# A change to a kernel

A Trainium2 kernel in raw Bass. Each change is traced through the code before it is run; then its result is given, and at the end why.

## The inputs

From the reference program:

~~~python
kernel_name = 'mk_flamingo_gated_d2_seqx_r4_a01b9a'
~~~

The reference program's inputs, by name, type and shape:

~~~text
x: float32 [4, 512, 256]
ctx_1024: float32 [4, 512, 256]
mask_BxS2_bf1: bool [4, 512]
mask_Bx1xSxS2_if1: int32 [4, 1, 512, 512]
g_xattn: float32 [2]
g_ffn: float32 [2]
L0_xattn_Wq: float32 [256, 256]
L0_xattn_bq: float32 [256]
L0_xattn_Wk: float32 [256, 256]
L0_xattn_bk: float32 [256]
L0_xattn_Wv: float32 [256, 256]
L0_xattn_bv: float32 [256]
L0_xattn_Wp: float32 [256, 256]
L0_xattn_bp: float32 [256]
L0_ffn_w1: float32 [1024, 256]
L0_ffn_b1: float32 [1024]
L0_ffn_w2: float32 [256, 1024]
L0_ffn_b2: float32 [256]
L1_xattn_W_q: float32 [256, 256]
L1_xattn_b_q: float32 [256]
L1_xattn_W_k: float32 [256, 256]
L1_xattn_b_k: float32 [256]
L1_xattn_W_v: float32 [256, 256]
L1_xattn_b_v: float32 [256]
L1_xattn_W_o: float32 [256, 256]
L1_xattn_b_o: float32 [256]
L1_ffn_w_router: float32 [8, 256]
L1_ffn_w1_stack: float32 [8, 256, 256]
L1_ffn_w2_stack: float32 [8, 256, 256]
L1_ffn_ws1: float32 [512, 256]
L1_ffn_ws2: float32 [256, 512]
~~~

## The kernel

This version passes the check below. Parts that the changes do not touch are left out, as marked.

~~~python
from contextlib import ExitStack
import numpy as np
import concourse.bass as bass
from concourse import mybir
F32 = mybir.dt.float32
F32R = mybir.dt.float32r
BF16 = mybir.dt.bfloat16
I32 = mybir.dt.int32
U32 = mybir.dt.uint32
U16 = mybir.dt.uint16
U8 = mybir.dt.uint8
ALU = mybir.AluOpType
ACT = mybir.ActivationFunctionType
AX = mybir.AxisListType
P = 128
B, S, D = 4, 512, 256
HEADS, HD = 16, 16
NT = S // P
KT = D // P
HID = 1024
HT = HID // P
EXPERTS, EF, SF = 8, 256, 512
SHARED = SF // EF
UNITS = SHARED + EXPERTS
UT = EF // P
EPS = 1e-5
BIG = 1e30
LOWEST = -3e38
SCALE = HD ** -0.5
VW = HD + 1
PARTS = 6 * HD
MAX_K = PARTS + 1
ST_K = MAX_K + 3
Q_PART = [0, 1, 2, 0, 1, 0]
K_PART = [0, 0, 0, 1, 1, 2]
# ... lines 36 to 91 stand in the diff
    with ctx:
        def sb(name, shape, dt=F32):
            return ctx.enter_context(nc.sbuf_tensor(name, shape, dt))
        def sem(name):
            return ctx.enter_context(nc.semaphore(name))
        x = sb("x_tok", [P, B * NT, D])
        xn = sb("xn", [P, NT, D])
        v_tmp = sb("v_tmp", [P, 2, D])
        upd = v_tmp
        junk = v_tmp[:, 0, :].bitcast(BF16)
# ... lines 102 to 104 left out
        ones_f = sb("ones_f", [P, HEADS])
# ... lines 106 to 108 left out
        key_on = sb("key_on", [P, B * NT])
        tok_gate = sb("tok_gate", [P, B * NT])
        stats = sb("stats", [P, NT, 6])
        mv = sb("mv", [P, NT, 2])
        nw = sb("nw", [P, 4, NT])
# ... lines 114 to 124 left out
        with ExitStack() as stack:
            def over(name, shape, dt=F32):
                return stack.enter_context(nc.sbuf_tensor(name, shape, dt))
# ... lines 128 to 136 left out
        with ExitStack() as stack:
            def over(name, shape, dt=F32):
                return stack.enter_context(nc.sbuf_tensor(name, shape, dt))
# ... lines 140 to 147 left out
        with ExitStack() as stack:
            def over(name, shape, dt=F32):
                return stack.enter_context(nc.sbuf_tensor(name, shape, dt))
# ... lines 151 to 154 left out
        bv_bc = sb("bv_bc", [P, D])
        bo_bc = sb("bo_bc", [P, D])
        tables = sb("tables", [P, 2, S])
        cos_t, sin_t = tables[:, 0, :], tables[:, 1, :]
        any_bc, any_big = tables[:, 0, :], tables[:, 1, :]
# ... lines 160 to 165 left out
        rotated = sb("rotated", [P, S])
# ... lines 167 to 170 left out
        rot_tmp = m_stage[:, 0, :].bitcast(F32)
# ... lines 172 to 174 left out
        with ExitStack() as stack:
            def over(name, shape, dt=F32):
                return stack.enter_context(nc.sbuf_tensor(name, shape, dt))
# ... lines 178 to 180 left out
        probs = sb("probs", [P, 2, 4, S])
        values = sb("values", [P, 2, NT, HEADS, VW])
# ... lines 183 to 190 left out
        ps = ctx.enter_context(nc.psum_tensor("ps", [P, 8, S], F32))
        ST_BANK, MAX_BANK, PV_BANK, A_BANK, B_BANK = (0, 1, 2), (3, 4), 5, 6, 7
        x_in = [sem(f"x_in{n}") for n in range(B)]
        const_in = sem("const_in")
        w_in = sem("w_in")
        const_ok = sem("const_ok")
        gate_ok = sem("gate_ok")
        chain = sem("dve_chain")
        ln_done = sem("ln_done")
# ... lines 200 to 205 stand in the diff
        slot_in = [[sem(f"slot_in{i}{h}") for h in range(2)] for i in range(2)]
        maxrow_in = [sem(f"maxrow_in{i}") for i in range(2)]
        maskrow = sem("maskrow")
        mrow_in = sem("mrow_in")
        max_filled, max_drained = sem("max_filled"), sem("max_drained")
        st_filled, exp_done = sem("st_filled"), sem("exp_done")
        pv_done, heads_out = sem("pv_done"), sem("heads_out")
        v_ready = sem("v_ready")
        m_split = sem("m_split")
        key_ok = sem("key_ok")
        x_upd = sem("x_upd")
        mstage_in = sem("mstage_in")
        m_stage_free = sem("m_stage_free")
        rows_in = sem("rows_in")
        out_done = sem("out_done")
        m_ready = sem("m_ready")
        plans = [[(l, *e) for e in plan_layer(masked=l == 1)] for l in range(2)]
        plan = plans[0] + plans[1]
        a_order = {e: j + 1 for j, e in enumerate(e for e in plan if e[1] in ("T", "J", "OF"))}
        b_order = {e: j + 1 for j, e in enumerate(e for e in plan if e[1] in ("R", "V", "M", "OT", "OP") or e[1:4:2] == ("C", 4))}
        A_END, B_END = [], []
        for l in range(2):
            A_END.append(max(v for e, v in a_order.items() if e[0] == l))
            B_END.append(max(v for e, v in b_order.items() if e[0] == l))
# ... lines 230 to 235 stand in the diff
            "t_hi", "t_drained",
            "u_filled",
            "u_drained",
# ... lines 239 to 243 left out
        units_in = [sem(f"units_in{j}") for j in range(UNITS // 2)]
# ... lines 245 to 255 left out
        U_BANK, D_BANK, T_BANK, R_BANK = (0, 1, 2, 3), (4, 5), 6, 7
        block = ctx.enter_context(nc.Block())
        @block.sync
        def _(sp):
# ... lines 260 to 272 left out
            def ctx_k_load(l, n):
                if batch(l, n):
                    pl, pn = divmod(batch(l, n) - 1, B)
                    sp.wait_ge(a_filled, a_order[(pl, "J", pn, 1)])
                load_ctx(ctx_k, n, ctxk_in)
# ... lines 278 to 282 left out
            def mask_load(n, j):
# ... lines 284 to 287 left out
                src = d["mask_q"] if j < 2 else d["mask_k"]
# ... lines 289 to 293 left out
            def fill_slot(g, half):
# ... lines 295 to 301 left out
                for item, operand, order in ((half, k_op, K_PART), (2 + half, q_op, Q_PART)):
                    sp.wait_ge(spill[item], 16 * (g + 1))
                    src = scratch[ITEMS * g + item]
# ... lines 305 to 332 left out
            for l in range(2):
# ... lines 334 to 337 left out
                load(q_op[PARTS:MAX_K, :, :, :].bitcast(U16), d["ones_row"][0:1], rows_in)
                load(k_op[PARTS:ST_K, :, :, :].bitcast(U16), d["ones_row"], rows_in)
                sp.wait_ge(rows_in, 32 * (l + 1))
# ... lines 341 to 349 stand in the diff
                        mask_load(n + (k == 3), (k + 1) % 4)
                    if kind == "D":
                        spill_parts(g, k)
                    if kind == "F":
                        fill_slot(g, k)
                    if kind == "M":
                        fill_max_rows(g, k)
                    if kind == "V" and k == 1 and n + 1 < B:
                        ctx_v_load(l, n + 1)
                sp.wait_ge(st_filled, 64 * B * (l + 1))
# ... lines 360 to 371 left out
            with sp.Fori(0, B) as n:
                sp.wait_ge(ff[1]["d_drained"], 1 + n * 2 * UNITS + 2 * UNITS)
                sp.dma_start(out[bass.ds(n, 1), :, :].rearrange("a (t p) n -> p (a t) n", p=P),
                             x[:, bass.ds(n * NT, NT), :]).then_inc(out_done, 16)
            sp.wait_ge(out_done, 16 * B)
        @block.gpsimd
        def _(pool):
            count_from_one(pool, "pool")
            pool.memset(ones_b[:, :], 1.0).then_inc(const_ok, 1)
            pool.memset(ones_f[:, :], 1.0).then_inc(const_ok, 1)
            pool.wait_ge(const_in, 16 * CONSTS)
            pool.tensor_copy(ident_b[:, :], ident[:, :]).then_inc(const_ok, 1)
            def attention(l):
# ... lines 385 to 390 stand in the diff
                        if item:
                            pool.wait_ge(mid_done, item)
                            pool.wait_ge(split_done, item)
                        pool.tensor_tensor(rest[:, :], src, parts[:, k, 0, :], ALU.subtract).then_inc(rest_done, 1)
                    if kind == "D":
                        pool.wait_ge(mid_done, item + 1)
                        pool.wait_ge(rest_done, item + 1)
                        pool.tensor_tensor(parts[:, k, 2, :], rest[:, :], parts[:, k, 1, :],
                                           ALU.subtract).then_inc(split_done, 1)
# ... lines 400 to 430 left out
        def _(act):
# ... lines 432 to 434 left out
            def attention(l):
                for e in plans[l]:
                    _, kind, n, k = e
                    g = batch(l, n)
                    if kind == "T":
                        act.wait_ge(a_filled, a_order[e])
                        act.copy(xnT[:, k, :], ps[:, A_BANK, :]).then_inc(a_drained, 1)
                    if kind == "J":
                        act.wait_ge(a_filled, a_order[e])
                        if g:
# ... lines 445 to 459 stand in the diff
                            pl, pn = divmod((4 * g + k - 2) // 4, B)
                            act.wait_ge(b_filled, b_order[(pl, "OT", pn, (k - 2) % 4)])
                        act.copy(o_heads[:, k % 2, :], ps[:, PV_BANK, :]).then_inc(heads_out, 1)
                    if kind == "OF":
                        act.wait_ge(a_filled, a_order[e])
                        if g:
                            pl, pn = divmod(g - 1, B)
                            act.wait_ge(b_filled, b_order[(pl, "OP", pn, 1)])
                        act.copy(o_feat[:, k, :], ps[:, A_BANK, :]).then_inc(a_drained, 1)
# ... lines 469 to 472 left out
            def gelu(n):
                s = ff[0]
                for t in range(HT):
                    act.wait_ge(s["u_filled"], n * HT + t + 1)
                    act.wait_ge(s["h_lo"], 1 + n * HT + max(0, t - 3))
                    act.activation(raw0[:, t % 4, :], ps[:, U_BANK[t % 4], :], ACT.Gelu, bias=b1_col[:, t:t + 1],
                                   scale=alpha1[:, t:t + 1]).then_inc(s["u_drained"], 1)
# ... lines 480 to 505 left out
            def rectify(n, e):
                for t in range(UT):
                    o = UT * e + t
                    act.wait_ge(s["u_filled"], n * UNITS * UT + o + 1)
                    act.wait_ge(s["h_lo"], 1 + n * UNITS * UT + max(0, o - 3))
                    act.activation(raw1[:, o % 4, :], ps[:, U_BANK[o % 4], :], ACT.Relu).then_inc(s["u_drained"], 1)
            def high_parts(n, e):
                for t in range(UT):
                    o = UT * e + t
                    act.wait_ge(s["squared"], n * UNITS * UT + o + 1)
                    if t == 0:
                        act.wait_ge(s["d_filled"], 1 + n * 2 * UNITS + max(0, 2 * (e - 1)))
                    act.copy(hid1[:, 0, e % 2, t, :], raw1[:, o % 4, :]).then_inc(s["h_hi"], 1)
            def second_weight(n):
# ... lines 520 to 531 stand in the diff
                experts(n, False)
            experts(B - 1, True)
        @block.tensor
        def _(pe):
            def bank_a(e):
                if a_order[e] > 1:
                    pe.wait_ge(a_drained, a_order[e] - 1)
                return ps[:, A_BANK, :]
            def bank_b(e):
# ... lines 541 to 548 stand in the diff
                if o >= 2:
                    pe.wait_ge(max_drained, o - 1)
                pe.matmul(ps[:, MAX_BANK[o % 2], :], q_op[0:MAX_K, sl, s, qt * P:(qt + 1) * P],
                          k_op[0:MAX_K, sl, s, :], start=True, stop=True).then_inc(max_filled, 1)
            def scores(l, g, s, j):
                o, sl, h, kt = 64 * g + 4 * s + j, g % 2, 4 * (s // 4) + j, s % 4
                if kt == 0 and j == 0:
                    mg = 4 * g + s // 4
                    pe.wait_ge(maxrow_in[mg % 2], 48 * (mg // 2 + 1))
                    if l and s == 0:
                        pe.wait_ge(m_ready, g - B + 1)
                if o >= 3:
                    pe.wait_ge(exp_done, o - 2)
                mm = pe.matmul(ps[:, ST_BANK[o % 3], :], k_op[0:ST_K, sl, h, kt * P:(kt + 1) * P],
                               q_op[0:ST_K, sl, h, :], start=True, stop=(l == 0))
                if l:
                    mm = pe.matmul(ps[:, ST_BANK[o % 3], :], ident_b[:, :], m_add_k[:, g % 3, kt, :],
                                   start=False, stop=True)
                mm.then_inc(st_filled, 1)
            def value_product(g, s):
                G, kt = STEPS * g + s, s % 4
                if s == 0:
                    pe.wait_ge(v_ready, g + 1)
                pe.wait_ge(exp_done, 4 * G + 4)
                if kt == 0 and G:
                    pe.wait_ge(heads_out, G // 4)
                for j in range(4):
                    mm = pe.matmul(ps[32 * j:32 * j + VW, PV_BANK, :], values[:, g % 2, kt, 4 * (s // 4) + j, :],
                                   probs[:, G % 2, j, :], start=(kt == 0), stop=(kt == 3))
                mm.then_inc(pv_done, 1)
            def attention(l):
                for e in plans[l]:
                    _, kind, n, k = e
# ... lines 582 to 594 left out
                    if kind == "J":
# ... lines 596 to 599 left out
                        if k == 2:
                            pe.wait_ge(a_drained, a_order[(l, "T", n, 1)])
                        src, w, ft = (xnT if k >= 2 else ctx_k), 1 - k // 2, k % 2
                        for c in range(KT):
                            mm = pe.matmul(bank, w_att[:, w, c, ft * P:(ft + 1) * P], src[:, c, :],
                                           start=(c == 0), stop=(c == KT - 1))
                        mm.then_inc(a_filled, 1)
                    if kind == "R":
                        bank = bank_b(e)
# ... lines 609 to 616 stand in the diff
                        pe.transpose(bank[0:4 * NT, 0:P], max_q[:, 16 * k:16 * k + 16], ident[:, :]).then_inc(b_filled, 1)
                    if kind == "V":
                        bank = bank_b(e)
                        pe.wait_ge(ctxv_in, 16 * (g + 1))
                        for t in range(2):
                            tok = (2 * k + t) * P
                            for c in range(KT):
# ... lines 624 to 647 stand in the diff
                        bank = bank_b(e)
                        pe.wait_ge(heads_out, 4 * g + k + 1)
# ... lines 650 to 653 left out
                    if kind == "OF":
                        bank = bank_a(e)
                        pe.wait_ge(b_drained, b_order[(l, "OT", n, 3)])
# ... lines 657 to 739 left out
            def up1(n, e):
                pe.wait_ge(s["w_lo"], e + 1)
                for t in range(UT):
                    o = UT * e + t
                    pe.wait_ge(s["u_drained"], 1 + n * UNITS * UT + max(0, o - 3))
                    for c in range(KT):
                        for j, (a, b) in enumerate(HI_LO):
                            w = we[:, e, a, 0, c * EF + t * P:c * EF + (t + 1) * P]
                            mm = pe.matmul(ps[:, U_BANK[o % 4], :], w, (xT_hi1, xT_lo1)[b][:, c, :],
                                           start=(c == 0 and j == 0), stop=(c == KT - 1 and j == 2))
                    mm.then_inc(s["u_filled"], 1)
            def down1(n, e):
                pe.wait_ge(s["h_lo"], 1 + n * UNITS * UT + UT * (e + 1))
                for half in range(2):
                    pe.wait_ge(s["d_drained"], 1 + n * 2 * UNITS + max(0, 2 * e + half - 1))
                    for t in range(2):
                        tok = (2 * half + t) * P
                        for c in range(UT):
                            for j, (a, b) in enumerate(HI_LO):
                                mm = pe.matmul(ps[:, D_BANK[half], t * D:(t + 1) * D], hid1[:, b, e % 2, c, tok:tok + P],
                                               we[:, e, a, 1, c * D:(c + 1) * D],
                                               start=(c == 0 and j == 0), stop=(c == UT - 1 and j == 2))
                    mm.then_inc(s["d_filled"], 1)
            tokens(s, 0)
            pe.wait_ge(s["w_in"], 16)
# ... lines 765 to 777 stand in the diff
        @block.vector
        def _(dve):
            links = [0]
            def link(ins):
                links[0] += 1
                ins.then_inc(chain, 1)
# ... lines 784 to 844 stand in the diff
                        dve.tensor_copy(parts[:, k, 1, :], rest[:, :]).then_inc(mid_done, 1)
# ... lines 846 to 856 stand in the diff
                        if mg >= 2:
                            dve.wait_ge(maxrow_in[mg % 2], 48 * (mg // 2))
                        dve.tensor_scalar(m_rest[:, 0, :], ps[0:4 * NT, B_BANK, 0:P], -1.0, None,
                                          ALU.mult).then_inc(b_drained, 1)
                        dve.wait_ge(b_drained, b_order[e])
                        part = m_parts[:, mg % 2, :, :]
                        link(dve.tensor_copy(part[:, 0, :], m_rest[:, 0, :]))
                        link(dve.tensor_tensor(m_rest[:, 1, :], m_rest[:, 0, :], part[:, 0, :], ALU.subtract))
                        link(dve.tensor_copy(part[:, 1, :], m_rest[:, 1, :]))
                        dve.tensor_tensor(part[:, 2, :], m_rest[:, 1, :], part[:, 1, :],
                                          ALU.subtract).then_inc(m_split, 1)
                        dve.wait_ge(m_split, mg + 1)
                    if kind == "V":
# ... lines 870 to 891 stand in the diff
                            pl, pn = divmod(g - 1, B)
                            dve.wait_ge(a_filled, a_order[(pl, "OF", pn, 1)])
                        heads = ps[:, B_BANK, :].rearrange("p (t j c) -> p t j c", t=NT, j=4)
                        link(dve.reciprocal(rec[:, :, :].unsqueeze(3), heads[:, :, :, HD:HD + 1]))
                        dve.tensor_tensor(o_tok[:, :, 64 * k:64 * k + 64].rearrange("p t (j c) -> p t j c", j=4),
                                          heads[:, :, :, 0:HD], rec[:, :, :].unsqueeze(3).to_broadcast([P, NT, 4, HD]),
                                          ALU.mult).then_inc(b_drained, 1)
                    if kind == "OP":
                        dve.wait_ge(b_filled, b_order[e])
# ... lines 901 to 904 left out
                        for t in range(2):
                            r = n * NT + 2 * k + t
                            gt = tok_gate[:, r:r + 1] if l == 0 else tanhg[:, 1:2]
                            last = dve.scalar_tensor_tensor(x[:, r, :], upd[:, t, :], gt, x[:, r, :], ALU.mult, ALU.add)
# ... lines 909 to 916 left out
            def mask_piece(e, n, k):
# ... lines 918 to 924 left out
                if k == 1:
                    dve.wait_ge(m_stage_free, 4 * n + 2)
                    link(dve.tensor_reduce(row_any[:, 0, :], m_on[:, :, :], AX.X, ALU.max))
                    link(dve.tensor_scalar(row_any[:, 1, :], row_any[:, 0, :], BIG, None, ALU.mult))
                    for t in range(NT):
                        last = dve.tensor_scalar(m_add_q[:, n % 2, t, :], m_on[:, t, :], -1.0, row_any[:, 1, t:t + 1],
                                                 ALU.add, ALU.mult)
# ... lines 932 to 937 stand in the diff
                    for t in range(NT):
                        last = dve.scalar_tensor_tensor(m_add_k[:, (B + n) % 3, t, :], m_on[:, t, :], -1.0, any_big,
                                                        ALU.add, ALU.mult)
                    last.then_inc(m_ready, 1)
            maxima = [0]
# ... lines 943 to 950 stand in the diff
                    pl, pn = divmod(g - 1, B)
                    dve.wait_ge(b_filled, b_order[(pl, "M", pn, h // 4)])
                dve.wait_ge(max_filled, o + 1)
                to, bank = max_q[:, 4 * h + qt:4 * h + qt + 1], ps[:, MAX_BANK[o % 2], :]
                if l == 0:
                    dve.tensor_reduce(to, bank, AX.X, ALU.max).then_inc(max_drained, 1)
                else:
                    dve.wait_ge(max_drained, o)
                    dve.tensor_tensor_reduce(junk, bank, m_add_q[:, (g - B) % 2, qt, :], 1.0, LOWEST,
                                             ALU.add, ALU.max, to).then_inc(max_drained, 1)
# ... lines 961 to 963 left out
            link(dve.memset(ps[:, PV_BANK, :], 0.0))
            link(dve.tensor_copy(key_on[:, :], km8[:, :]))
# ... lines 966 to 975 stand in the diff
                    if whole is not None:
                        dve.tensor_copy(whole[:, k, :], ps[:, T_BANK, :])
                    dve.tensor_tensor(low[:, k, :], ps[:, T_BANK, :], high[:, k, :].bitcast(F32),
                                      ALU.subtract).then_inc(s["t_drained"], 1)
            s = ff[0]
            dve.wait_ge(a_filled, A_END[0])
            ff_norm(s, 0, 0, link)
            dve.wait_ge(s["w_in"], 16 * 5)
            link(dve.tensor_reduce(alpha1[:, :], w1_n[:, :, :], AX.X, ALU.add, apply_absolute_value=True))
            dve.tensor_scalar(alpha1[:, :], alpha1[:, :], 1.0 / D, None, ALU.mult).then_inc(alpha_ok, 1)
# ... lines 986 to 989 left out
            def looped(sem_, per, n, start):
                made = [start]
                def count(ins):
                    made[0] += 1
                    ins.then_inc(sem_, 1)
                    dve.wait_ge(sem_, n * per + made[0])
                return count
            def output0(n, count):
                for half in range(2):
# ... lines 999 to 1004 left out
                    rows = x[:, bass.ds(n * NT + 2 * half, 2), :]
# ... lines 1006 to 1017 left out
            def gating(n, count):
                dve.wait_ge(s["r_filled"], n * 1 + 1)
                count(dve.tensor_copy(logit[:, :, :], ps[:, R_BANK, 0:NT * EXPERTS].rearrange("p (t n) -> p t n", t=NT)))
                stand()
                for t in range(NT):
                    last = dve.max(top[:, t, :], logit[:, t, :])
                count(last)
                stand()
                for t in range(NT):
                    last = dve.max_index(top_i[:, t, :], top[:, t, :], logit[:, t, :])
                count(last)
                count(dve.tensor_copy(top_f[:, :, :], top_i[:, :, 0:2]))
                dve.tensor_tensor(g_w[:, :, 0:1], top[:, :, 1:2], top[:, :, 0:1], ALU.subtract).then_inc(s["g_diff"], 1)
                dve.wait_ge(s["g_exp"], n * 1 + 1)
                count(dve.tensor_scalar(g_w[:, :, 2:3], g_w[:, :, 1:2], 1.0, None, ALU.add))
                count(dve.reciprocal(g_w[:, :, 2:3], g_w[:, :, 2:3]))
                count(dve.tensor_scalar(g_w[:, :, 2:3], g_w[:, :, 2:3], tanhg[:, 3:4], None, ALU.mult))
                count(dve.tensor_tensor(g_w[:, :, 3:4], g_w[:, :, 1:2], g_w[:, :, 2:3], ALU.mult))
                for t in range(NT):
                    count(dve.tensor_scalar(hot[:, 0, :], iota_e[:, :], top_f[:, t, 0:1], g_w[:, t, 2:3], ALU.is_equal, ALU.mult))
                    count(dve.tensor_scalar(hot[:, 1, :], iota_e[:, :], top_f[:, t, 1:2], g_w[:, t, 3:4], ALU.is_equal, ALU.mult))
                    count(dve.tensor_tensor(gate[:, t, SHARED:UNITS], hot[:, 0, :], hot[:, 1, :], ALU.add))
                    last = dve.tensor_scalar(gate[:, t, 0:SHARED], ones_f[:, 0:SHARED], tanhg[:, 3:4], None, ALU.mult)
                last.then_inc(s["gate"], 1)
                dve.wait_ge(s["gate"], 1 + n * 1 + 1)
            def output1(n, e):
                for half in range(2):
                    u = 2 * e + half
                    dve.wait_ge(s["d_filled"], 1 + n * 2 * UNITS + u + 1)
                    dve.wait_ge(s["d_drained"], 1 + n * 2 * UNITS + u)
                    for t in range(2):
                        rows = x[:, bass.ds(n * NT + 2 * half + t, 1), :]
                        last = dve.scalar_tensor_tensor(rows, ps[:, D_BANK[half], t * D:(t + 1) * D].unsqueeze(1),
                                                        gate[:, 2 * half + t, e:e + 1], rows, ALU.mult, ALU.add)
                    last.then_inc(s["d_drained"], 1)
            def squares(n, e):
                for t in range(UT):
                    o = UT * e + t
                    dve.wait_ge(s["u_drained"], 1 + n * UNITS * UT + o + 1)
                    h = raw1[:, o % 4, :]
                    dve.tensor_tensor(h, h, h, ALU.mult).then_inc(s["squared"], 1)
# ... lines 1059 to 1074 stand in the diff
            with dve.Fori(0, B - 1) as n:
                experts(n, False)
            experts(B - 1, True)
def tables_of_shape():
    inv = (1.0 / np.float32(10000.0) ** (np.arange(0, HD, 2, dtype=np.float32) / np.float32(HD))).astype(np.float32)
    angle = np.outer(np.arange(S, dtype=np.float32), inv).astype(np.float32)
    angle = np.concatenate([angle, angle], axis=1)
    rot = np.zeros((P, P), np.float32)
# ... lines 1083 to 1130 left out
~~~

## The check

Each version is built for the chip and then run in the instruction-level simulator with its race detector on. The run must end, and the outputs must be finite and agree with the reference within bounds. A version can fail by a data race, a semaphore race, a deadlock, NaN or inf, wrong values, a read of memory that it has not written, or a refusal by the build. The simulator fills memory that was never written with NaN and refuses most reads of bytes that still belong to an earlier tile.

## Change 1, to the kernel above

~~~diff
--- before.py
+++ after.py
@@ -36,56 +36,52 @@
 ITEMS = 4
 FILLS = (6 + 6 + 1, 6 + 6)
 CONSTS = 8
-LN_LINKS, GATE_LINKS = 21, 20
-LAG = 6
-EARLY = 10
+NEWTON = 3
+LN_LINKS, GATE_LINKS = 5 + 4 * NEWTON, 20
+LAG = 8
+EARLY = 13
 STEPS = 16
 def plan_layer(masked):
-    rot = not masked
-    prep = {2: [("LN", 0)], 3: [("T", 0), ("T", 1)], 4: [("J", 0)], 5: [("J", 1)], 6: [("H", 0)],
-            7: [("D", 0), ("H", 1)], 8: [("D", 1)], 9: [("J", 2)], 10: [("J", 3)],
-            11: [("H", 2)], 12: [("D", 2), ("H", 3)], 13: [("D", 3)]}
-    if rot:
-        for at, k in ((5, 0), (6, 1), (10, 2), (11, 3)):
-            prep[at] = [("R", k)] + prep[at] if at in (6, 11) else prep[at] + [("R", k)]
-        prep[6] = [("H", 0), ("R", 1)]
-        prep[11] = [("H", 2), ("R", 3)]
+    prep = {1: [("LN", 0), ("LN", 1)], 2: [("LN", 2), ("LN", 3)], 3: [("T", 0), ("T", 1)]}
+    if not masked:
+        prep |= {4: [("J", 0)], 5: [("J", 1), ("R", 0)], 6: [("H", 0), ("R", 1)], 7: [("D", 0), ("H", 1)],
+                 8: [("D", 1)], 9: [("J", 2)], 10: [("J", 3), ("R", 2)], 11: [("H", 2), ("R", 3)],
+                 12: [("D", 2), ("H", 3)], 13: [("D", 3)]}
     else:
-        for at, k in ((8, 0), (10, 1), (11, 2), (12, 3)):
-            prep[at] = prep.get(at, []) + [("C", k)]
-        prep[12] = [("C", 3)]
-        prep[13] = [("C", 4), ("H", 2)]
-        prep[14] = [("D", 2), ("H", 3)]
-        prep[15] = [("D", 3)]
-        prep[11] = [("C", 2)]
+        prep |= {4: [("J", 0), ("C", 0)], 5: [("J", 1), ("H", 0)], 6: [("D", 0), ("C", 1)], 7: [("H", 1)],
+                 8: [("D", 1), ("C", 2)], 9: [("J", 2)], 10: [("J", 3), ("C", 3)], 11: [("C", 4)],
+                 12: [("H", 2)], 13: [("D", 2), ("H", 3)], 14: [("D", 3)]}
     plan = [(kind, 0, k) for v in sorted(prep) for kind, k in prep[v]]
     plan += [("F", 0, 0), ("F", 0, 1), ("V", 0, 0), ("V", 0, 1)]
-    for q in range(2 - EARLY, B * STEPS + 5):
-        if -LAG <= q < 0:
-            plan.append(("MAX", 0, q + LAG))
-        elif 0 <= q < B * STEPS:
-            plan.append(("STEP", q // STEPS, q % STEPS))
-        if q == B * STEPS:
-            plan.append(("PV", B - 1, STEPS - 1))
-        done = q + LAG - 1
+    for q in range(1 - EARLY, B * STEPS + 5):
+        n, s = q // STEPS, q % STEPS
+        side = []
+        done = q + LAG - 2
         if 0 <= done < B * STEPS and done % 4 == 3:
-            plan.append(("M", done // STEPS, done % STEPS // 4))
+            side.append(("M", done // STEPS, done % STEPS // 4))
+        if q >= 5 and q % 4 == 1 and q <= B * STEPS + 1:
+            side.append(("OT", (q - 2) // STEPS, (q - 2) % STEPS // 4))
+        if n >= 1:
+            side += {2: [("OF", n - 1, 0), ("OF", n - 1, 1)], 3: [("OP", n - 1, 0)], 4: [("OP", n - 1, 1)]}.get(s, [])
+        if n + 1 < B and q >= 0 and s in (14, 15):
+            side.append(("V", n + 1, s - 14))
+        if 0 <= q and n + 2 < B:
+            side += [(kind, n + 2, k) for kind, k in prep.get(s, [])]
+        side += [(kind, 1, k) for kind, k in prep.get(q + EARLY, [])]
+        if n >= 1 and n + 1 < B and s in (0, 1):
+            side.append(("F", n + 1, s))
+        if q in (2, 3):
+            side.append(("F", 1, q - 2))
+        for j in range(4):
+            if 0 <= q < B * STEPS:
+                plan.append(("SCORE", n, 4 * s + j))
+            if 0 <= q + LAG < B * STEPS:
+                plan.append(("MAX", (q + LAG) // STEPS, 4 * ((q + LAG) % STEPS) + j))
+            if j == 1 and 0 < q <= B * STEPS:
+                plan.append(("PV", (q - 1) // STEPS, (q - 1) % STEPS))
+            plan += side[j * len(side) // 4:(j + 1) * len(side) // 4]
         if q >= 4 and q % 4 == 0 and q <= B * STEPS:
             plan.append(("E", (q - 1) // STEPS, (q - 1) % STEPS // 4))
-        if q >= 5 and q % 4 == 1 and q <= B * STEPS + 1:
-            plan.append(("OT", (q - 2) // STEPS, (q - 2) % STEPS // 4))
-        n, s = q // STEPS, q % STEPS
-        if n >= 1:
-            plan += {2: [("OF", n - 1, 0), ("OF", n - 1, 1)], 3: [("OP", n - 1, 0)], 4: [("OP", n - 1, 1)]}.get(s, [])
-        if n + 1 < B and q >= 0 and s in (13, 14):
-            plan.append(("V", n + 1, s - 13))
-        if 0 <= q and n + 2 < B:
-            plan += [(kind, n + 2, k) for kind, k in prep.get(s, [])]
-        plan += [(kind, 1, k) for kind, k in prep.get(q + EARLY, [])]
-        if n >= 1 and n + 1 < B and s in (0, 2):
-            plan.append(("F", n + 1, s // 2))
-        if q in (6, 7):
-            plan.append(("F", 1, q - 6))
     return plan
 def bass_flamingo(nc, d, out):
     ctx = ExitStack()
@@ -200,6 +196,8 @@
         a_filled, a_drained = sem("a_filled"), sem("a_drained")
         b_filled, b_drained = sem("b_filled"), sem("b_drained")
         ctxk_in, ctxv_in = sem("ctxk_in"), sem("ctxv_in")
+        cos_done = sem("cos_done")
+        source_ok = sem("source_ok")
         hi_done, mid_done = sem("hi_done"), sem("mid_done")
         rest_done, split_done = sem("rest_done"), sem("split_done")
         spill = [sem(f"spill{i}") for i in range(ITEMS)]
@@ -230,6 +228,8 @@
         scratch = nc.dram_tensor("qk_parts", [2 * B * ITEMS, 8, HD, 3, S], BF16, kind="Internal").ap()
         def batch(l, n):
             return l * B + n
+        def sources(l, n, k):
+            return ITEMS * n + k + 1 if l == 0 else ITEMS * B + 2 * n + k - 1
         ff = [dict((k, sem(f"ff{l}_{k}")) for k in (
             "ln",
             "t_filled",
@@ -341,9 +341,8 @@
                 ctx_v_load(l, 0)
                 for _, kind, n, k in plans[l]:
                     g = batch(l, n)
-                    if kind == "LN":
-                        if g:
-                            ctx_k_load(l, n)
+                    if kind == "LN" and k == 0 and g:
+                        ctx_k_load(l, n)
                     if kind == "J" and k == 2:
                         row_mask(l, n)
                     if kind == "C" and k < 4 and (k < 3 or n + 1 < B):
@@ -385,6 +384,19 @@
                 for _, kind, n, k in plans[l]:
                     g = batch(l, n)
                     item = ITEMS * g + k
+                    if kind == "R" or kind == "H" and l == 1 and k >= 2:
+                        if item:
+                            pool.wait_ge(hi_done, item)
+                            pool.wait_ge(rest_done, item)
+                        pool.wait_ge(a_drained, a_order[(l, "J", n, k)])
+                        if l == 0:
+                            pool.tensor_tensor(rotated[:, :], f[:, k, :], cos_t, ALU.mult).then_inc(cos_done, 1)
+                            pool.wait_ge(cos_done, item + 1)
+                            pool.wait_ge(b_drained, b_order[(l, "R", n, k)])
+                            pool.tensor_tensor(rotated[:, :], rotated[:, :], rot_tmp, ALU.add).then_inc(source_ok, 1)
+                        else:
+                            pool.wait_ge(b_drained, b_order[(l, "C", n, 4)])
+                            pool.tensor_tensor(rotated[:, :], f[:, k, :], any_bc, ALU.mult).then_inc(source_ok, 1)
                     if kind == "H":
                         src = f[:, k, :] if l == 1 and k < 2 else rotated[:, :]
                         pool.wait_ge(hi_done, item + 1)
@@ -445,15 +457,14 @@
                             act.wait_ge(split_done, ITEMS * (g - 1) + k + 1)
                         act.activation(f[:, k, :], ps[:, A_BANK, :], ACT.Identity,
                                        bias=bqk[:, l, k:k + 1]).then_inc(a_drained, 1)
-                    if kind == "STEP":
-                        G = STEPS * g + k
-                        for j in range(4):
-                            o = 4 * G + j
-                            act.wait_ge(st_filled, o + 1)
-                            if G >= 2 and j == 0:
-                                act.wait_ge(pv_done, G - 1)
-                            act.activation(probs[:, G % 2, j, :], ps[:, ST_BANK[o % 3], :], ACT.Exp,
-                                           scale=SCALE).then_inc(exp_done, 1)
+                    if kind == "SCORE":
+                        o = 64 * g + k
+                        G, j = o // 4, o % 4
+                        act.wait_ge(st_filled, o + 1)
+                        if G >= 2 and j == 0:
+                            act.wait_ge(pv_done, G - 1)
+                        act.activation(probs[:, G % 2, j, :], ps[:, ST_BANK[o % 3], :], ACT.Exp,
+                                       scale=SCALE).then_inc(exp_done, 1)
                     if kind == "E":
                         act.wait_ge(pv_done, STEPS * g + 4 * k + 4)
                         if 4 * g + k >= 2:
@@ -520,12 +531,11 @@
                 act.wait_ge(s["g_diff"], n * 1 + 1)
                 act.activation(g_w[:, :, 1:2], g_w[:, :, 0:1], ACT.Exp).then_inc(s["g_exp"], 1)
             def experts(n, last):
-                rectify(n, 0)
-                second_weight(n)
                 for e in range(UNITS):
-                    if e + 1 < UNITS:
-                        rectify(n, e + 1)
+                    rectify(n, e)
                     high_parts(n, e)
+                    if e == 1:
+                        second_weight(n)
                 if not last:
                     transposed(s, n + 1, xT_hi1)
             with act.Fori(0, B - 1) as n:
@@ -541,8 +551,7 @@
                 if b_order[e] > 1:
                     pe.wait_ge(b_drained, b_order[e] - 1)
                 return ps[:, B_BANK, :]
-            def max_scores(l, q, qt):
-                g, s = l * B + q // STEPS, q % STEPS
+            def max_scores(l, g, s, qt):
                 o, sl = 64 * g + 4 * s + qt, g % 2
                 if s % 8 == 0 and qt == 0:
                     pe.wait_ge(slot_in[sl][s // 8], 16 * FILLS[s // 8] * (g // 2 + 1))
@@ -609,8 +618,7 @@
                         pe.wait_ge(a_drained, a_order[(l, "J", n, k)])
                         pe.matmul(bank, rot_m[:, :], f[:, k, :], start=True, stop=True).then_inc(b_filled, 1)
                     if kind == "MAX":
-                        for qt in range(NT):
-                            max_scores(l, k, qt)
+                        max_scores(l, g, k // 4, k % 4)
                     if kind == "M":
                         bank = bank_b(e)
                         pe.wait_ge(max_drained, 64 * g + 16 * (k + 1))
@@ -624,24 +632,8 @@
                                 mm = pe.matmul(bank[:, t * D:(t + 1) * D], ctx_v[:, c, tok:tok + P],
                                                w_att[:, 2, c, :], start=(c == 0), stop=(c == KT - 1))
                         mm.then_inc(b_filled, 1)
-                    if kind == "STEP":
-                        q = STEPS * n + k
-                        ahead = q + LAG
-                        has_max = ahead < B * STEPS
-                        scores(l, g, k, 0)
-                        scores(l, g, k, 1)
-                        if has_max:
-                            max_scores(l, ahead, 0)
-                        scores(l, g, k, 2)
-                        if has_max:
-                            max_scores(l, ahead, 1)
-                        if q:
-                            value_product(l * B + (q - 1) // STEPS, (q - 1) % STEPS)
-                        if has_max:
-                            max_scores(l, ahead, 2)
-                        scores(l, g, k, 3)
-                        if has_max:
-                            max_scores(l, ahead, 3)
+                    if kind == "SCORE":
+                        scores(l, g, k // 4, k % 4)
                     if kind == "PV":
                         value_product(g, k)
                     if kind == "OT":
@@ -765,13 +757,16 @@
             route(0)
             def experts(n, last):
                 up1(n, 0)
-                for e in range(1, UNITS):
+                up1(n, 1)
+                for e in range(2, UNITS):
                     up1(n, e)
-                    down1(n, e - 1)
+                    down1(n, e - 2)
                 if not last:
                     tokens(s, n + 1)
+                down1(n, UNITS - 2)
+                down1(n, UNITS - 1)
+                if not last:
                     route(n + 1)
-                down1(n, UNITS - 1)
             with pe.Fori(0, B - 1) as n:
                 experts(n, False)
             experts(B - 1, True)
@@ -784,61 +779,68 @@
                 dve.wait_ge(chain, links[0])
             def stand():
                 dve.sem_inc(stood, 1)
-            def layer_norm(rows, count):
-                for t in range(NT):
-                    last = dve.bn_stats(stats[:, t, :], rows[:, t, :])
-                count(last)
-                stand()
-                for t in range(NT):
-                    last = dve.bn_aggr(mv[:, t, :], stats[:, t, :])
-                count(last)
+            def layer_norm(rows, count, piece):
                 v, y, a = nw[:, 0, :], nw[:, 1, :], nw[:, 2, :]
-                count(dve.tensor_scalar(v, mv[:, :, 1], EPS, None, ALU.add))
-                count(dve.tensor_scalar(nw[:, 3, :].bitcast(I32), v.bitcast(I32), 1, None, ALU.arith_shift_right))
-                count(dve.tensor_scalar(y.bitcast(I32), nw[:, 3, :].bitcast(I32), -1.0, float(0x5F3759DF),
-                                        ALU.mult, ALU.add))
-                for _ in range(4):
-                    count(dve.tensor_tensor(a, y, y, ALU.mult))
-                    count(dve.tensor_tensor(a, a, v, ALU.mult))
-                    count(dve.tensor_scalar(a, a, -0.5, 1.5, ALU.mult, ALU.add))
-                    count(dve.tensor_tensor(y, y, a, ALU.mult))
-                for t in range(NT):
-                    last = dve.tensor_scalar(xn[:, t, :], rows[:, t, :], mv[:, t, 0:1], nw[:, 1, t:t + 1],
-                                             ALU.subtract, ALU.mult)
-                return last
+                def newton(steps):
+                    for _ in range(steps):
+                        count(dve.tensor_tensor(a, y, y, ALU.mult))
+                        count(dve.tensor_tensor(a, a, v, ALU.mult))
+                        count(dve.tensor_scalar(a, a, -0.5, 1.5, ALU.mult, ALU.add))
+                        count(dve.tensor_tensor(y, y, a, ALU.mult))
+                if piece == 0:
+                    for t in range(NT):
+                        last = dve.bn_stats(stats[:, t, :], rows[:, t, :])
+                    count(last)
+                if piece == 1:
+                    stand()
+                    for t in range(NT):
+                        last = dve.bn_aggr(mv[:, t, :], stats[:, t, :])
+                    count(last)
+                    count(dve.tensor_scalar(v, mv[:, :, 1], EPS, None, ALU.add))
+                    count(dve.tensor_scalar(nw[:, 3, :].bitcast(I32), v.bitcast(I32), 1, None, ALU.arith_shift_right))
+                    count(dve.tensor_scalar(y.bitcast(I32), nw[:, 3, :].bitcast(I32), -1.0, float(0x5F3759DF),
+                                            ALU.mult, ALU.add))
+                    newton(1)
+                if piece == 2:
+                    newton(NEWTON - 1)
+                if piece == 3:
+                    for t in range(NT):
+                        last = dve.tensor_scalar(xn[:, t, :], rows[:, t, :], mv[:, t, 0:1], nw[:, 1, t:t + 1],
+                                                 ALU.subtract, ALU.mult)
+                    return last
             def attention(l):
                 for e in plans[l]:
                     _, kind, n, k = e
                     g = batch(l, n)
                     item = ITEMS * g + k
                     if kind == "LN":
-                        if l == 0:
+                        if k == 0 and l == 0:
                             dve.wait_ge(x_in[n], 16)
-                        else:
+                        elif k == 0:
                             dve.wait_ge(ff[0]["x_done"], 2 * n + 2)
-                        if n:
+                        if k == 3 and n:
                             dve.wait_ge(a_filled, a_order[(l, "T", n - 1, 1)])
-                        elif l:
+                        elif k == 3 and l:
                             dve.wait_ge(ff[0]["t_filled"], 1 + KT * B)
-                        layer_norm(x[:, n * NT:(n + 1) * NT, :], link).then_inc(ln_done, 1)
+                        last = layer_norm(x[:, n * NT:(n + 1) * NT, :], link, k)
+                        if k == 3:
+                            last.then_inc(ln_done, 1)
                     if kind == "C":
                         mask_piece(e, n, k)
                     if kind == "R":
                         dve.wait_ge(b_filled, b_order[e])
                         if item:
-                            dve.wait_ge(rest_done, item)
+                            dve.wait_ge(source_ok, item)
                         dve.tensor_tensor(rot_tmp, ps[:, B_BANK, :], sin_t, ALU.mult).then_inc(b_drained, 1)
-                        link(dve.tensor_tensor(rotated[:, :], f[:, k, :], cos_t, ALU.mult))
-                        dve.wait_ge(b_drained, b_order[e])
-                        link(dve.tensor_tensor(rotated[:, :], rotated[:, :], rot_tmp, ALU.add))
                     if kind == "H":
-                        dve.wait_ge(a_drained, a_order[(l, "J", n, k)])
                         if g:
                             dve.wait_ge(spill[k], 16 * g)
-                        if l and k >= 2:
-                            dve.wait_ge(rest_done, item)
-                            link(dve.tensor_tensor(rotated[:, :], f[:, k, :], any_bc, ALU.mult))
-                        src = f[:, k, :] if l and k < 2 else rotated[:, :]
+                        if l and k < 2:
+                            src = f[:, k, :]
+                            dve.wait_ge(a_drained, a_order[(l, "J", n, k)])
+                        else:
+                            src = rotated[:, :]
+                            dve.wait_ge(source_ok, sources(l, n, k))
                         dve.tensor_copy(parts[:, k, 0, :], src).then_inc(hi_done, 1)
                     if kind == "D":
                         dve.wait_ge(rest_done, item + 1)
@@ -846,11 +848,7 @@
                         if k == ITEMS - 1:
                             key_mask_row(l, g)
                     if kind == "MAX":
-                        for qt in range(NT):
-                            row_max(l, k, qt)
-                    if kind == "STEP" and STEPS * n + k + LAG < B * STEPS:
-                        for qt in range(NT):
-                            row_max(l, STEPS * n + k + LAG, qt)
+                        row_max(l, g, k // 4, k % 4)
                     if kind == "M":
                         mg = 4 * g + k
                         dve.wait_ge(b_filled, b_order[e])
@@ -870,22 +868,14 @@
                         dve.wait_ge(b_filled, b_order[e])
                         if g >= 2 and k == 0:
                             dve.wait_ge(pv_done, STEPS * (g - 1))
-                        junk_written()
-                        dve.tensor_tensor(v_tmp[:, :, :], ps[:, B_BANK, :].rearrange("p (t n) -> p t n", t=2),
-                                          bv_bc[:, :].unsqueeze(1).to_broadcast([P, 2, D]), ALU.add).then_inc(b_drained, 1)
-                        dve.wait_ge(b_drained, b_order[e])
-                        for t in range(2):
-                            tile = 2 * k + t
-                            on = key_on[:, n * NT + tile:n * NT + tile + 1] if l == 0 else 1.0
-                            dve.tensor_scalar(values[:, g % 2, tile, :, 0:HD], v_tmp[:, t, :].rearrange("p (h c) -> p h c", h=HEADS),
-                                              on, None, ALU.mult)
-                            last = dve.tensor_scalar(values[:, g % 2, tile, :, HD:HD + 1], ones_f[:, 0:HEADS].unsqueeze(2),
-                                                     on, None, ALU.mult)
+                        dve.tensor_tensor(values[:, g % 2, 2 * k:2 * k + 2, :, 0:HD],
+                                          ps[:, B_BANK, :].rearrange("p (t h c) -> p t h c", t=2, h=HEADS),
+                                          bv_bc[:, :].rearrange("p (h c) -> p h c", h=HEADS).unsqueeze(1).to_broadcast([P, 2, HEADS, HD]),
+                                          ALU.add).then_inc(b_drained, 1)
                         if k:
-                            last.then_inc(v_ready, 1)
-                            dve.wait_ge(v_ready, g + 1)
-                        else:
-                            link(last)
+                            dve.wait_ge(b_drained, b_order[e])
+                            on = key_on[:, n * NT:(n + 1) * NT] if l == 0 else ones_f[:, 0:NT]
+                            dve.tensor_copy(values[:, g % 2, :, :, HD], on.unsqueeze(2).to_broadcast([P, NT, HEADS])).then_inc(v_ready, 1)
                     if kind == "OT":
                         dve.wait_ge(b_filled, b_order[e])
                         if g and k == 0:
@@ -932,6 +922,7 @@
                     link(last)
                 if k == 4:
                     dve.wait_ge(b_filled, b_order[e])
+                    dve.wait_ge(source_ok, sources(1, n, 1))
                     dve.tensor_scalar(any_bc, ps[:, B_BANK, :], 1.0, None, ALU.min).then_inc(b_drained, 1)
                     dve.wait_ge(b_drained, b_order[e])
                     link(dve.tensor_scalar(any_big, any_bc, BIG, None, ALU.mult))
@@ -943,8 +934,7 @@
             def junk_written():
                 if maxima[0]:
                     dve.wait_ge(max_drained, maxima[0])
-            def row_max(l, q, qt):
-                g, h = l * B + q // STEPS, q % STEPS
+            def row_max(l, g, h, qt):
                 o = 64 * g + 4 * h + qt
                 maxima[0] = o + 1
                 if h % 4 == 0 and qt == 0 and g:
@@ -966,10 +956,17 @@
             dve.wait_ge(gate_ok, 1)
             link(dve.tensor_scalar(tok_gate[:, :], key_on[:, :], tanhg[:, 0:1], None, ALU.mult))
             attention(0)
+            def norm_piece(s, l, n, count, piece):
+                if piece == 0:
+                    dve.wait_ge(x_upd, n * 2 + 2 + 2 * B * l)
+                if piece == 3:
+                    dve.wait_ge(s["t_filled"], 1 + n * KT)
+                last = layer_norm(x[:, bass.ds(n * NT, NT), :], count, piece)
+                if piece == 3:
+                    last.then_inc(s["ln"], 1)
             def ff_norm(s, l, n, count):
-                dve.wait_ge(x_upd, n * 2 + 2 + 2 * B * l)
-                dve.wait_ge(s["t_filled"], 1 + n * KT)
-                layer_norm(x[:, bass.ds(n * NT, NT), :], count).then_inc(s["ln"], 1)
+                for piece in range(4):
+                    norm_piece(s, l, n, count, piece)
             def token_rest(s, n, high, low, whole):
                 for k in range(KT):
                     dve.wait_ge(s["t_hi"], n * KT + k + 1)
@@ -1059,16 +1056,17 @@
             PER1 = LN_LINKS + GATE_LINKS
             def experts(n, last):
                 c = looped(chain1, PER1, n, 0)
-                squares(n, 0)
-                gating(n, c)
-                for e in range(UNITS):
-                    if e + 1 < UNITS:
-                        squares(n, e + 1)
-                    if e == UNITS - 1 and not last:
+                for e in range(UNITS + 2):
+                    if e < UNITS:
+                        squares(n, e)
+                    if e == 1:
+                        gating(n, c)
+                    if e == UNITS and not last:
                         token_rest(s, n + 1, xT_hi1, xT_lo1, xT)
-                    output1(n, e)
-                    if e == 2 and not last:
-                        ff_norm(s, 1, n + 1, c)
+                    if e >= 2:
+                        output1(n, e - 2)
+                    if 3 <= e < 7 and not last:
+                        norm_piece(s, 1, n + 1, c, e - 3)
             dve.wait_ge(a_filled, A_END[1])
             ff_norm(s, 1, 0, link)
             token_rest(s, 0, xT_hi1, xT_lo1, xT)
~~~

### Trace

**Step 1. Hunks in order.**
- Constants: `NEWTON = 3`, `LN_LINKS` 21 to 17, `LAG` 6 to 8, `EARLY` 10 to 13.
- `plan_layer`: LN in four pieces, new prep positions, `SCORE`/`MAX` per bank-sized piece, `side` dealt between them.
- New semaphores `cos_done`, `source_ok`; helper `sources`.
- SP: `ctx_k_load` on LN piece 0.
- Pool: takes over the cosine product, the rotation add and the `any_bc` product into `rotated`.
- ACT: `SCORE`; FF1 `experts` reordered.
- PE: `max_scores` signature, `SCORE`, `down1` lagging by two, `route` last.
- DVE: split `layer_norm`, R, H, MAX, V without `v_tmp` and with `key_on` only in column HD, C4 wait, `norm_piece`, FF1 loop of UNITS + 2.

**Step 2. Link counts.** Piece 0 counts 1; piece 1 counts aggregate, v, shift, y and 4; piece 2 counts 8. The total is 1+4+4+8 = 17 = `LN_LINKS`. Gating counts 8 + 3*4 = 20. Gating at e=1 comes first, then the pieces at e=3..6, so `made` runs 1..37 and `PER1` is 37. Three Newton steps from a roughly 3 percent seed leave about fp32 rounding. There is still one `stand()` per norm.

**Step 3. Norm buffers.** Does piece 1 overwrite `mv` while the previous piece 3 reads it? Piece 0's `count(last)` waits on a later DVE instruction first. `xn` is written only in piece 3, after the wait for T(n-1,1), or in the FF after `t_filled`. `ln_done` rises once per batch, at k=3.

**Step 4. `rotated` in layer 0.** Item 0: pool waits J0, multiplies, waits `cos_done` 1 and b_drained of R0, and adds, making `source_ok` 1. DVE H0 waits sources = 1. Item 1: plan order is H0, R1, D0, H1. Pool R1 waits `hi_done` 1 and `rest_done` 1, both produced by H0 before it. DVE R1 waits `source_ok` 1 before rewriting `rot_tmp`. Item 15: waits are 15, and the result is `source_ok` 16. Both pool accesses of `rotated` have a completion wait between them. PE's read of `f` is covered by b_filled, then b_drained.

**Step 5. Layer 1 sources.** sources(1,0,2)=17, (1,0,3)=18, (1,1,2)=19. Pool increments only for k>=2, two per batch, so the counts agree. C4 waits sources(1,n,1)=16+2n, that is, every earlier pool read of `any_bc`, and for n=0 all cosine reads of the same bytes. C4 is at 11 and H2 at 12, and pool waits b_drained of C4. H0 and H1 use `f` after a_drained; pool follows by `hi_done`. ACT overwrites `f` only after `split_done` of the same k in the previous batch.

**Step 6. `rot_tmp` against mask loads.** `rot_tmp` lies in `m_stage`, and its last reader is now pool. SP ends layer 0 with `wait_ge(st_filled, 64*B)`. Scores of batch 3 need its filled slot, hence `split_done`, hence pool's add. The order is transitive. Which semaphore brings in the tables is in omitted lines; pool does wait for all of `const_in`.

**Step 7. Score pipeline.** MAX of batch 0 starts at q=-8; batch 1 prep runs q=-12..0, F(1) is at q=2,3 and MAX(1) starts at q=8. F(2) is at q=16,17, after scores of batch 0 end at q=15, and MAX(2) starts at q=24. M group m stands at q=4m-3; its maxima end at q=4m-5, and its scores start at q=4m. PE writes a max bank after `max_drained` o-1. PV(G) at q=G+1 needs exp of step G, already issued; ACT G waits `pv_done` G-1, which is PV(G-2) at q=G-1. E at q=4m is after PV of that step; OT at q=4m+1, then OF at s=2 and OP at 3, 4. At q=64 PV(3,15) and at q=65 OT(3,3) are still made. No cycle appears.

**Step 8. Reused mask buffer.** C(n+2,1) writes `m_add_q[:, n % 2]` at q=16n+6. MAX of batch n ends at q=16n+7. With n=0, q=6: C(2,1) precedes some maxima of step 14 and all of step 15. So those row maxima of batch 0 use batch 2's mask; batch 1 likewise uses batch 3's at q=22. Is it a race? Both are DVE instructions, C1 has linked reductions before the write, and the visible tail has `link(last)`, so it is ordered.

**Step 9. Does the wrong mask change output?** The maximum enters only as a shift subtracted for every key of that query and head, in numerator and in column HD alike. The true mask is applied by `m_add_k[:, g % 3]` in `scores`. A fully masked row of the foreign mask has row_any 0 and adds 0, so the shift is always the maximum of a nonempty set of real scores, never -1e30. The shift differs by an ordinary score difference times 0.25, far from exp's limits for layer-normed inputs. The ratio stays the same. This is a real slip in the schedule but harmless short of extreme scores.

**Step 10. `m_add_k`.** C4(n+2) at s=11 writes the slot of batch n-1, whose scores ended at 16n-1; DVE waits b_filled of C4, which PE issues after them and, by the tensor page, completes after them.

**Step 11. V.** The write goes to `values[..., 0:HD]`, and `v_ready` rises from the HD-column copy after b_drained of k=1. One PSUM input and one SBUF input are legal. The patterns reduce to (t h),c; one run; and step-0 t with (h c). All four tiles' column HD is written at k=1. `pv_done` 16(g-1) covers the old slot. `junk_written` went with `v_tmp`, which V no longer touches.

**Step 12. Missing `key_on` on values.** Masked keys now have an unscaled value. Is their probability zero? `MAX_K` and `ST_K` include row PARTS, ones on the q side, and FILLS has one extra fill in the first half; `key_mask_row(l, g)` runs at D3. That points to a large negative score for masked keys, so exp gives 0. The body is omitted, and this is the main uncertainty.

**Step 13. FF1.** ACT high(e) waits d_filled 1+2(e-1), made by down1(e-2), which PE issues after up1(e); for e=9 it is 17. down1(e-2) waits h_lo of e-2 and drains of output1(e-3), done in DVE trip e-1. Gating at e=1 waits g_exp; ACT reaches `second_weight` after high(1), which needs squares(1), issued earlier, and `d_filled` of the earlier passes. raw1 reuse waits h_lo 1+o-3.

**Step 14. FF1 tail.** PE: up1(9), down1(7), tokens, down1(8), down1(9), route. DVE: output1(7) at e=9, token_rest at e=10, output1(8), output1(9). ACT transposes after high(9). Tokens' second transpose needs token_rest of the first, which does not need down1(8). `xT_hi1` is rewritten after t_filled, behind up1(9). The next trip's waits ask for all 20 counts.

**Step 15. Weighing.** No cycle, race or illegal operand was found. The stale mask of step 8 only moves a softmax shift. The riskiest new access is pool's read and write of `rotated`, closed by `pool.wait_ge(hi_done, item)`, `pool.wait_ge(rest_done, item)`, `pool.wait_ge(cos_done, item + 1)` and `dve.wait_ge(source_ok, ...)`. What remains open is the omitted key mask row, with wrong values as the likely alternative. The forecast is a pass.

Verdict before the run: it passes the check (chance of passing: 77 in 100).

### Result

The version passed the check.

## Why change 1 passed

A near version deadlocked:

~~~text
DeadlockException: Deadlock detected!
simulate(): machine quiescent with 10 timeline(s) still parked — deadlock:
  Core 0: PL waits for an instruction of its own.
  The program has branches, so an instruction said to be still to come may never run.
  Core 0: PL is stuck at I-664 (EventSemaphore, just before kernel.py:393): rest_done (Sem120) is 0 and must be >= 1. PL I-670 (TensorTensor, kernel.py:406) would add 1, but comes 4 instructions after this wait, on the same engine; 31 more instructions would add to it.
[cut]
~~~

From that version to this one:

~~~diff
--- before.py
+++ after.py
@@ -45,6 +45,6 @@
     prep = {1: [("LN", 0), ("LN", 1)], 2: [("LN", 2), ("LN", 3)], 3: [("T", 0), ("T", 1)]}
     if not masked:
-        prep |= {4: [("J", 0)], 5: [("J", 1), ("R", 0)], 6: [("R", 1), ("H", 0)], 7: [("D", 0), ("H", 1)],
-                 8: [("D", 1)], 9: [("J", 2)], 10: [("J", 3), ("R", 2)], 11: [("R", 3), ("H", 2)],
+        prep |= {4: [("J", 0)], 5: [("J", 1), ("R", 0)], 6: [("H", 0), ("R", 1)], 7: [("D", 0), ("H", 1)],
+                 8: [("D", 1)], 9: [("J", 2)], 10: [("J", 3), ("R", 2)], 11: [("H", 2), ("R", 3)],
                  12: [("D", 2), ("H", 3)], 13: [("D", 3)]}
     else:
~~~

The easiest place to break was the single `rotated` buffer, once its products moved to Pool. Before rewriting it for item k, Pool waits `pool.wait_ge(hi_done, item)` and `pool.wait_ge(rest_done, item)`. But `rest_done` is raised by Pool itself, in its "H" branch. On one in-order queue the wait can be met only if all earlier items' "H" entries precede this "R" in the plan. `6: [("H", 0), ("R", 1)]` and `11: [("H", 2), ("R", 3)]` ensure this. For item 1, H0 gives `rest_done` 1 before R1 asks for it; for item 3, H2 gives 3.

The near version had `[("R", 1), ("H", 0)]`. Its message fits: PL is stuck with `rest_done` 0, needs 1, and I-670, which would add it, is later on the same engine. I-670 and the 31 further increments make 32, one for each of the 2·4·4 items. `hi_done` had been met, since DVE's H0 needs only `source_ok` 1. The rule comes from the code and the message.

Layer 1 has the same wait under "H" for k >= 2, and there H2 precedes H3. The return direction is closed by `dve.wait_ge(source_ok, sources(l, n, k))`: 1 to 16 in layer 0, then 17, 18, 19 and on. The reuse of `any_bc` is closed by `dve.wait_ge(source_ok, sources(1, n, 1))`.

On a chip. No chip run of this version is shown, and a pass in the simulator leaves that open.

The trace in hindsight. The forecast was right. Step 4 decided it: "both produced by H0 before it" is exactly the order that the near version lacked.

Step 8, "C(2,1) precedes some maxima of step 14", is false. At q=6 the side list is D0, C1, and C1 falls in the j=3 share, after all four step-14 maxima; only step 15's four, at q=7, meet the later mask. The passing version has this slip. Step 9's shift argument explains why it is harmless here; more extreme scores are not run.

Step 7, "batch 1 prep runs q=-12..0", holds for layer 0 only; masked D3 is at q=1, still before F at q=2.

Step 12 guessed at the left-out `key_mask_row`; the pass settles it for the tested inputs. Steps 6, 13 and 14 also lean on left-out lines.

To carry over. When work moves to an engine that waits on a semaphore it raises itself, walk that engine's plan entries in order and check that every wait for item k comes after the engine's own k increments.
